# Schedule rework: late stages moved one batch later, weight setup spread over more steps, a hand-ordered drain, and the matching waits and loop bounds

A Trainium2 kernel in raw Bass, reviewed for correctness before it was run.

## The reference

~~~python
import numpy as np
import jax
import jax.numpy as jnp
def _softmax(x, axis=-1):
    return jax.nn.softmax(x, axis=axis)
def _gelu(x):
    return jax.nn.gelu(x, approximate=True)
def _silu(x):
    return jax.nn.silu(x)
def _sigmoid(x):
    return jax.nn.sigmoid(x)
def _layernorm(x, axis=-1, eps=1e-05):
    m = jnp.mean(x, axis=axis, keepdims=True)
    v = jnp.var(x, axis=axis, keepdims=True)
    return (x - m) / jnp.sqrt(v + eps)
def _scatter_add(tgt, idx, src, axis=0):
    return tgt.at[idx].add(src)
def _segment_sum(src, seg, n):
    return jax.ops.segment_sum(src, seg, n)
kernel_name = 'mk_seq_postln_d1_jaxref_r4_9f0d09'
def setup_inputs(seed: int=0):
    np.random.seed(seed)
    _w = jnp.asarray
    def _L0_attn_setup():
        import jax, jax.numpy as jnp
        import numpy as np
        NUM_HEADS = 16
        LORA_SCALE = 32.0 / 8.0
        ROPE_BASE = 10000.0
        def make_sincos(seq_len, dim):
            pos = jnp.arange(seq_len, dtype=jnp.float32)
            i = jnp.arange(0, dim, 2, dtype=jnp.float32) / dim
            theta = pos[:, None] / ROPE_BASE ** i[None, :]
            return (jnp.sin(theta), jnp.cos(theta))
        def apply_rope(x, sin, cos):
            x_even = x[..., 0::2]
            x_odd = x[..., 1::2]
            rot_even = x_even * cos - x_odd * sin
            rot_odd = x_even * sin + x_odd * cos
            return jnp.stack([rot_even, rot_odd], axis=-1).reshape(x.shape)
        key = jax.random.key(seed)
        ks = jax.random.split(key, 9)
        B, T, D, R = (4, 512, 256, 8)
        s = 1.0 / np.sqrt(D)
        return {'query': jax.random.normal(ks[0], (B, T, D), dtype=jnp.float32), 'wq': jax.random.normal(ks[1], (D, D), dtype=jnp.float32) * s, 'wk': jax.random.normal(ks[2], (D, D), dtype=jnp.float32) * s, 'wv': jax.random.normal(ks[3], (D, D), dtype=jnp.float32) * s, 'wo': jax.random.normal(ks[4], (D, D), dtype=jnp.float32) * s, 'Aq': jax.random.normal(ks[5], (D, R), dtype=jnp.float32) * s, 'Bq': jax.random.normal(ks[6], (R, D), dtype=jnp.float32) * 0.01, 'Av': jax.random.normal(ks[7], (D, R), dtype=jnp.float32) * s, 'Bv': jax.random.normal(ks[8], (R, D), dtype=jnp.float32) * 0.01}
    _L0_attn_in = _L0_attn_setup()
    def _L0_ffn_setup():
        import jax, jax.numpy as jnp
        import numpy as np
        D_MODEL = 256
        EXPANSION = 4
        D_HIDDEN = D_MODEL * EXPANSION
        NUM_STAGES = int(np.log2(D_HIDDEN))
        def butterfly(y, weights, dim):
            lead = y.shape[:-1]
            for stage in range(weights.shape[0]):
                s = 2 ** stage
                nb = dim // (2 * s)
                yr = y.reshape(*lead, nb, 2, s)
                a = yr[..., 0, :]
                b = yr[..., 1, :]
                w = weights[stage].reshape(nb, s, 2, 2)
                na = w[..., 0, 0] * a + w[..., 0, 1] * b
                nb2 = w[..., 1, 0] * a + w[..., 1, 1] * b
                y = jnp.stack([na, nb2], axis=-2).reshape(*lead, dim)
            return y
        key = jax.random.key(seed)
        ks = jax.random.split(key, 6)
        B, S = (4, 512)
        x = jax.random.normal(ks[0], (B, S, D_MODEL), jnp.float32)
        W_exp = jax.random.normal(ks[1], (D_MODEL, D_HIDDEN), jnp.float32) * 0.02
        b_exp = jnp.zeros((D_HIDDEN,), jnp.float32)
        up_weights = jax.random.normal(ks[2], (NUM_STAGES, D_HIDDEN // 2, 2, 2), jnp.float32) * 0.02
        up_bias = jnp.zeros((D_HIDDEN,), jnp.float32)
        down_weights = jax.random.normal(ks[3], (NUM_STAGES, D_HIDDEN // 2, 2, 2), jnp.float32) * 0.02
        W_con = jax.random.normal(ks[4], (D_HIDDEN, D_MODEL), jnp.float32) * 0.02
        b_con = jnp.zeros((D_MODEL,), jnp.float32)
        down_bias = jnp.zeros((D_MODEL,), jnp.float32)
        return dict(x=x, W_exp=W_exp, b_exp=b_exp, up_weights=up_weights, up_bias=up_bias, down_weights=down_weights, W_con=W_con, b_con=b_con, down_bias=down_bias)
    _L0_ffn_in = _L0_ffn_setup()
    _d = {'L0_attn_query': _L0_attn_in['query'], 'L0_attn_wq': _L0_attn_in['wq'], 'L0_attn_wk': _L0_attn_in['wk'], 'L0_attn_wv': _L0_attn_in['wv'], 'L0_attn_wo': _L0_attn_in['wo'], 'L0_attn_Aq': _L0_attn_in['Aq'], 'L0_attn_Bq': _L0_attn_in['Bq'], 'L0_attn_Av': _L0_attn_in['Av'], 'L0_attn_Bv': _L0_attn_in['Bv'], 'L0_ffn_W_exp': _L0_ffn_in['W_exp'], 'L0_ffn_b_exp': _L0_ffn_in['b_exp'], 'L0_ffn_up_weights': _L0_ffn_in['up_weights'], 'L0_ffn_up_bias': _L0_ffn_in['up_bias'], 'L0_ffn_down_weights': _L0_ffn_in['down_weights'], 'L0_ffn_W_con': _L0_ffn_in['W_con'], 'L0_ffn_b_con': _L0_ffn_in['b_con'], 'L0_ffn_down_bias': _L0_ffn_in['down_bias']}
    _x0 = _d['L0_attn_query']
    _d['L0_attn_query'] = jax.random.normal(jax.random.fold_in(jax.random.key(seed), 1), (16, 512, 256), dtype=_x0.dtype)
    del _x0
    return _d
def reference(L0_attn_query, L0_attn_wq, L0_attn_wk, L0_attn_wv, L0_attn_wo, L0_attn_Aq, L0_attn_Bq, L0_attn_Av, L0_attn_Bv, L0_ffn_W_exp, L0_ffn_b_exp, L0_ffn_up_weights, L0_ffn_up_bias, L0_ffn_down_weights, L0_ffn_W_con, L0_ffn_b_con, L0_ffn_down_bias):
    def _L0_attn_ref(query, wq, wk, wv, wo, Aq, Bq, Av, Bv):
        import jax, jax.numpy as jnp
        import numpy as np
        NUM_HEADS = 16
        LORA_SCALE = 32.0 / 8.0
        ROPE_BASE = 10000.0
        def make_sincos(seq_len, dim):
            pos = jnp.arange(seq_len, dtype=jnp.float32)
            i = jnp.arange(0, dim, 2, dtype=jnp.float32) / dim
            theta = pos[:, None] / ROPE_BASE ** i[None, :]
            return (jnp.sin(theta), jnp.cos(theta))
        def apply_rope(x, sin, cos):
            x_even = x[..., 0::2]
            x_odd = x[..., 1::2]
            rot_even = x_even * cos - x_odd * sin
            rot_odd = x_even * sin + x_odd * cos
            return jnp.stack([rot_even, rot_odd], axis=-1).reshape(x.shape)
        B, T, D = query.shape
        H = NUM_HEADS
        dh = D // H
        q = query @ wq + query @ Aq @ Bq * LORA_SCALE
        k = query @ wk
        v = query @ wv + query @ Av @ Bv * LORA_SCALE
        def split(x):
            return x.reshape(B, T, H, dh).transpose(0, 2, 1, 3)
        q, k, v = (split(q), split(k), split(v))
        sin, cos = make_sincos(T, dh)
        q = apply_rope(q, sin, cos)
        k = apply_rope(k, sin, cos)
        scores = jnp.einsum('bhqd,bhkd->bhqk', q, k) / jnp.sqrt(jnp.float32(dh))
        causal = jnp.triu(jnp.ones((T, T), dtype=bool), k=1)
        scores = jnp.where(causal[None, None], jnp.float32(-1000000000.0), scores)
        attn = jax.nn.softmax(scores, axis=-1)
        out = jnp.einsum('bhqk,bhkd->bhqd', attn, v)
        out = out.transpose(0, 2, 1, 3).reshape(B, T, D)
        return out @ wo
    def _L0_ffn_ref(x, W_exp, b_exp, up_weights, up_bias, down_weights, W_con, b_con, down_bias):
        import jax, jax.numpy as jnp
        import numpy as np
        D_MODEL = 256
        EXPANSION = 4
        D_HIDDEN = D_MODEL * EXPANSION
        NUM_STAGES = int(np.log2(D_HIDDEN))
        def butterfly(y, weights, dim):
            lead = y.shape[:-1]
            for stage in range(weights.shape[0]):
                s = 2 ** stage
                nb = dim // (2 * s)
                yr = y.reshape(*lead, nb, 2, s)
                a = yr[..., 0, :]
                b = yr[..., 1, :]
                w = weights[stage].reshape(nb, s, 2, 2)
                na = w[..., 0, 0] * a + w[..., 0, 1] * b
                nb2 = w[..., 1, 0] * a + w[..., 1, 1] * b
                y = jnp.stack([na, nb2], axis=-2).reshape(*lead, dim)
            return y
        h = jnp.einsum('bsd,dh->bsh', x, W_exp) + b_exp
        h = butterfly(h, up_weights, D_HIDDEN)
        h = jax.nn.gelu(h + up_bias, approximate=False)
        h = butterfly(h, down_weights, D_HIDDEN)
        y = jnp.einsum('bsh,hd->bsd', h, W_con) + b_con
        return y + down_bias
    x = L0_attn_query
    x = _layernorm(x + _L0_attn_ref(x, L0_attn_wq, L0_attn_wk, L0_attn_wv, L0_attn_wo, L0_attn_Aq, L0_attn_Bq, L0_attn_Av, L0_attn_Bv), axis=-1)
    x = _layernorm(x + _L0_ffn_ref(x, L0_ffn_W_exp, L0_ffn_b_exp, L0_ffn_up_weights, L0_ffn_up_bias, L0_ffn_down_weights, L0_ffn_W_con, L0_ffn_b_con, L0_ffn_down_bias), axis=-1)
    return x
_drawn_inputs = setup_inputs
def setup_inputs(seed=0):
    import zlib
    import numpy as np
    out = dict(_drawn_inputs(seed))
    spreads = {'L0_ffn_b_exp': (0.0, 0.1),
     'L0_ffn_up_bias': (0.0, 0.1),
     'L0_ffn_b_con': (0.0, 0.1),
     'L0_ffn_down_bias': (0.0, 0.1)}
    factors = {'L0_attn_Aq': 3.421, 'L0_attn_Bq': 3.472, 'L0_attn_Av': 3.265, 'L0_attn_Bv': 3.17}
    for name, (base, spread) in spreads.items():
        noise = np.random.default_rng([zlib.crc32(name.encode()), seed]).standard_normal(out[name].shape)
        drawn = base * np.exp(spread * noise) if base else spread * noise
        out[name] = jnp.asarray(drawn.astype(out[name].dtype))
    for name, factor in factors.items():
        out[name] = (out[name] * factor).astype(out[name].dtype)
    return out
~~~

## The kernel before

This version passed the check below.

Parts that the change does not touch are left out, as marked.

~~~python
import concourse.bass as bass
from concourse import mybir
from contextlib import ExitStack
FP32 = mybir.dt.float32
BF16 = mybir.dt.bfloat16
F32R = mybir.dt.float32r
ALU = mybir.AluOpType
ACT = mybir.ActivationFunctionType
AX = mybir.AxisListType
B, T, D = 16, 512, 256
H, DH = 16, 16
HID = 1024
P = 128
NT = T // P
KD = D // P
NHT = HID // P
GH = 4
NG = H // GH
UG = 5
NU = NG * UG
LEAD = 8
R = 8
HP = H // 2
GP = GH // 2
ROWS = P // 2
NK = 3 * DH
NM = 2
EPS = 1e-5
LORA = 4.0
SCALE = 0.25
STAGES_IN = 7
STAGES_X = 3
NPAIR = HID // 2
DMA = 16
def spread(when, kind, first, per):
    return [(when, first + k, kind, sum(per[:k]), c) for k, c in enumerate(per)]
SETUP_UNITS = (
    [(-1, 6, "BU", 0, STAGES_IN - 1), (-1, 9, "EL", 0, 2), (-1, 6, "BD", 0, STAGES_IN - 1)] +
    spread(0, "UM", 0, [2] * 4) + [(0, 4, "ZL", 0, 1)] +
    spread(0, "XU", 4, [1] * 12) + [(0, 15, "XB", 0, 1)] + spread(0, "UT", 16, [1] * 4) +
    spread(1, "XD", 0, [1] * 12) + spread(1, "DM", 12, [3, 3, 2]))
def steps(i, static):
    out = []
    def put(kind, b, n=0, top=B):
        if not static or 0 <= b < top:
            out.append((kind, b, n))
    def setup(when, kind, n=0):
        if static and i == when:
            out.append((kind, 0, n))
    front = {0: [("QK", i + 1, 1)], 1: [("W1", i - 2, 7)], 2: [("QK", i + 1, 2), ("MT", i, 1)],
             3: [("PV", i - 1, 3)], 4: [("QK", i + 1, 3)], 5: [("W2B", i - 2, 0)], 6: [("W2B", i - 2, 1)],
             7: [("W2B", i - 2, 2), ("MT", i, 2)], 8: [("PV", i, 0)], 9: [("W2", i - 2, 3)],
             10: [("WO", i - 1, 0)], 11: [("WO", i - 1, 1)], 12: [("V", i + 1, 0), ("MT", i, 3)],
             13: [("PV", i, 1)], 14: [("XT", i - 1, 0), ("XT", i - 1, 1)], 15: [("W1", i - 1, 0)],
             16: [("W1", i - 1, 2)], 17: [("W1", i - 1, 4), ("MT", i + 1, 0)], 18: [("PV", i, 2)],
             19: [("QK", i + 2, 0)]}
    back = {0: [("W1", i - 2, 6)], 4: [("W2", i - 2, 0)], 5: [("W2", i - 2, 1)], 6: [("W2", i - 2, 2)],
            9: [("W2B", i - 2, 3)], 14: [("V", i + 1, 1)], 15: [("W1", i - 1, 1)], 16: [("W1", i - 1, 3)],
            17: [("W1", i - 1, 5)]}
    if static and i == -1:
        front[0] = [("QK", 0, 0), ("QK", 0, 1)]
        front[7], front[12], back[14] = [("V", 0, 0), ("V", 0, 1)], [], []
    after = {"MT": "MOUT", "W2B": "W2E", "PV": "OE"}
    def gemms(table, t):
        for kind, b, n in table.get(t, ()):
# ... lines 66 to 68 left out
    for t in range(NU):
# ... lines 70 to 141 left out
        if t == 11:
            put("LNS", i - 1, 0)
            put("XTL", i + 2, 0, B + 1)
        if t == 15:
            put("XHI", i + 2, 0, B + 1)
            put("FILL", i + 1, 2)
        if t == 16:
            put("XLO", i + 2, 0, B + 1)
        if t == 18:
            put("OUT", i - 2)
        if t == 19:
            put("ON", i, 0)
        put("SEL", i, t)
        for when, at, kind, n, count in SETUP_UNITS:
            if t == at:
                for k in range(n, n + count):
                    setup(when, kind, k)
    return out
ST_BANK = [m % 4 for m in range(2 * NU)]
ST_BEFORE = [max(k - 2 * NU * (k >= m) for k in range(2 * NU) if ST_BANK[k] == ST_BANK[m])
             for m in range(2 * NU)]
PER = {"PV": NG, "QK": 4, "V": 2, "MT": NG, "WO": 2, "XT": KD, "W1": NHT, "W2": NT, "UM": NHT, "UT": 4, "DM": NHT}
SHARED = [(kind, b - 5, n) for kind, b, n in steps(5, True) if kind in PER]
BANK = {(kind, n): k % 2 for k, (kind, _, n) in enumerate(SHARED)}
BANK.update({(kind, n): n % 2 for kind in ("UM", "UT", "DM") for n in range(PER[kind])})
BANK.update({(kind, n): BANK["W2", n] for kind in ("W2B", "W2E") for n in range(NT)})
BANK.update({("OE", n): BANK["PV", n] for n in range(NG)})
def layer(nc, xT_d, x_d, wqk_d, wv_d, lora_d, wo_d, wexpT_d, upin_d, dnin_d, wx_d, bx_d, wcon_d,
          bout_d, cs_d, ident_d, mask_d, out_d):
    ctx = ExitStack()
    with ctx:
        def sb(name, shape, dt=FP32):
            return ctx.enter_context(nc.sbuf_tensor(name, shape, dt))
        def pb(name, shape, dt=FP32):
            return ctx.enter_context(nc.psum_tensor(name, shape, dt))
        def sem(name):
            return ctx.enter_context(nc.semaphore(name))
# ... lines 179 to 223 left out
        with ExitStack() as before_w2:
            win_dn = before_w2.enter_context(nc.sbuf_tensor("win_dn", [P, 2, HID], FP32))
            tmp_x = before_w2.enter_context(nc.sbuf_tensor("tmp_x", [P, 2, D], FP32))
# ... lines 227 to 247 left out
        qk_scr = nc.dram_tensor("qk_scr", (B, 2, 3, DH, H, T), FP32, kind="Internal").ap()
        o_scr = nc.dram_tensor("o_scr", (B, NG, P, T), FP32, kind="Internal").ap()
        m_scr = nc.dram_tensor("m_scr", (B, NG, NM * GH * NT, P), FP32, kind="Internal").ap()
        r_scr = nc.dram_tensor("r_scr", (B, 2, 8, T), FP32, kind="Internal").ap()
# ... lines 252 to 270 left out
        pw1 = [sem("ln1_pow"), sem("ln2_pow")]
        lnd = [sem("ln1_done"), sem("ln2_done")]
        x1b_done, gelu_done, out_sent = sem("x1b_done"), sem("gelu_done"), sem("out_sent")
        c_in, wx_in, c_ready = sem("c_in"), sem("wx_in"), sem("c_ready")
        w_in = [sem("wqk_in"), sem("wv_in")]
        lo_in, cs_in, wz_in = sem("lora_in"), sem("cos_in"), sem("w_con_in")
        we_in = [sem(f"w_exp{k}_in") for k in range(2)]
        lora_mm, lora_add = sem("lora_mm"), sem("lora_add")
        win_in = [[sem(f"{w}_w{half}_in") for half in range(2)] for w in ("up", "down")]
        bf = [sem("up_stage"), sem("down_stage")]
        bx = [sem("up_cross"), sem("down_cross")]
        bt = [sem("up_products"), sem("down_products")]
        bb = sem("bias_stage")
        w_hi, w_lo = sem("w_hi"), sem("w_lo")
        w1h_done = sem("w1_hi_done")
        pool_c, scaled = sem("pool_c"), sem("cross_scaled")
        passed = {nc.sync: sem("sp_passed"), nc.vector: sem("dve_passed"), nc.gpsimd: sem("pool_passed")}
        FILLN = 4 * DMA
        QKN = 6 * DMA
        N_WX = 2
        block = ctx.enter_context(nc.Block())
        def each(eng, one):
            for i in (-1, 0, 1, 2):
                for s in steps(i, True):
                    one(s)
            with eng.Fori(3, B - 1) as i:
                for s in steps(i, False):
                    one(s)
            for i in (B - 1, B, B + 1):
                for s in steps(i, True):
                    one(s)
        def rotates_on(b):
            return nc.vector if isinstance(b, int) and b == 0 else nc.gpsimd
        def rotate(eng, b, n):
            eng.wait_ge(evac["QK"], 4 * b + 2 * n + 2)
            if n == 0:
                wait(eng, qk_out, QKN * b)
            eng.tensor_tensor(rot[:, n, 0, :], rope_in[:, 0, :], rope_in[:, 2, :], ALU.subtract)
            eng.tensor_tensor(rot[:, n, 1, :], rope_in[:, 1, :], rope_in[:, 3, :], ALU.add)\
                .then_inc(rope_done, 1)
        def rot_low(eng, b, n):
            eng.wait_ge(high_done, 2 * b + n + 1)
            eng.tensor_tensor(rot[:, n, :, :], rot[:, n, :, :], rot_hi[:, n, :, :].bitcast(FP32),
                              ALU.subtract).then_inc(low_done, 1)
        def x_low(eng, b):
            eng.wait_ge(xh_done, b + 1)
            eng.tensor_tensor(xT_lo[:, :, :], xT[:, :, :], xT_hi[:, :, :].bitcast(FP32),
                              ALU.subtract).then_inc(xl_done, 1)
        def wait(eng, s, value):
            if isinstance(value, int) and value <= 0:
                return
            eng.wait_ge(s, value)
        def hold(eng, s, value):
            if isinstance(value, int):
                wait(eng, s, value)
            else:
                eng.wait_ge(s, value)
                eng.sem_inc(passed[eng], 1)
        @block.sync
        def _(sp):
            sp.dma_start(lora, lora_d).then_inc(lo_in, DMA)
            sp.dma_start(xT[:, :, :], xT_d[0, :, :].rearrange("(k p) t -> p k t", p=P))\
              .then_inc(xT_in, DMA)
            sp.dma_start(cs[:, :, :], cs_d).then_inc(cs_in, DMA)
            sp.dma_start(ident[:, :], ident_d).then_inc(c_in, DMA)
            sp.dma_start(mask, mask_d).then_inc(c_in, DMA)
            sp.dma_start(wo[:, :, :], wo_d.rearrange("(k p) c -> p k c", p=P)).then_inc(c_in, DMA)
            sp.dma_start(w_x[:, :, :, :, :], wx_d).then_inc(wx_in, DMA)
            sp.dma_start(b_x[:, :, :], bx_d).then_inc(wx_in, DMA)
            sp.dma_start(b_out, bout_d.partition_broadcast(P)).then_inc(c_in, DMA)
            def one(step):
                kind, b, n = step
                if kind == "XTL":
                    hold(sp, xl_done, b)
                    hold(sp, on_done, 2 * b - 4)
                    sp.dma_start(xT[:, :, :], xT_d[b, :, :].rearrange("(k p) t -> p k t", p=P))\
                      .then_inc(xT_in, DMA)
                elif kind == "XRES":
                    hold(sp, x1b_done, 2 * b - 1 + n)
                    if isinstance(b, int) and b == 0:
                        sp.wait_ge(done["UT"], 4)
                    rows = x_d[b, 2 * n * P:2 * (n + 1) * P, :]
                    sp.dma_start(x_res[:, 2 * n:2 * n + 2, :], rows.rearrange("(a p) c -> p a c", p=P))\
                      .then_inc(xres_in[n], DMA)
                elif kind == "EL":
                    sp.wait_ge(bf[0], STAGES_IN - 1)
                    sp.dma_start(half_up[n][:, :, :],
                                 wexpT_d[n * NPAIR:(n + 1) * NPAIR, :].rearrange("(b p) c -> p b c", p=P))\
                      .then_inc(we_in[n], DMA)
                elif kind == "ZL":
                    sp.wait_ge(done["UM"], NHT)
                    sp.dma_start(ga[:, 0:NHT * D].rearrange("p (b c) -> p b c", b=NHT),
                                 wcon_d.rearrange("(b p) c -> p b c", p=P)).then_inc(wz_in, DMA)
# ... lines 364 to 385 left out
                elif kind == "MOUT":
                    hold(sp, evac["MT"], NG * b + n + 1)
                    sp.dma_start(m_scr[b, n, :, :], m_row[:, :]).then_inc(mrow_out, DMA)
                elif kind == "MROW":
                    hold(sp, mrow_out, DMA * (NG * b + n + 1))
                    for r in range(2):
                        sp.dma_start(q_st[ROWS * r + NK:ROWS * r + NK + NM, GP * n:GP * n + GP, :].bitcast(FP32),
                                     m_scr[b, n, GH * NT * r:GH * NT * (r + 1), :]
                                     .rearrange("(a x t) q -> a x (t q)", a=NM, x=GP)).then_inc(mrow_in, DMA)
                elif kind == "RAW":
                    hold(sp, evac["PV"], NG * b + n + 1)
                    sp.dma_start(o_scr[b, n, :, :], o_raw[:, :]).then_inc(raw_out, DMA)
                elif kind == "SMOC":
                    hold(sp, raw_out, DMA * (NG * b + 2 * n + 2))
                    hold(sp, done["WO"], 2 * b)
                    hold(sp, on_done, 2 * b + n)
                    both = o_scr[b, 2 * n:2 * n + 2, :, :].rearrange("g (h r) t -> (g h) r t", h=GH)
                    sp.dma_start(s_m[:, :], both[:, DH, :].rearrange("h (c t) -> h c t", c=8))\
                      .then_inc(sm_in, DMA)
                    sp.dma_start(o_c[:, n, :], both[:, 0:DH, :]).then_inc(oc_in, DMA)
                elif kind == "REC":
                    hold(sp, rcp_done, 2 * b + n + 1)
                    sp.dma_start(r_scr[b, n, :, :].rearrange("h (c t) -> (h c) t", c=8), r_m[:, :])\
                      .then_inc(rec_out, DMA)
                elif kind == "RB":
                    hold(sp, rec_out, DMA * (2 * b + n + 1))
                    hold(sp, on_done, 2 * b)
                    if n == 0:
                        hold(sp, xl_done, min(b + 3, B + 1) if isinstance(b, int) else b + 3)
                    sp.dma_start(r_b[:, n, :],
                                 r_scr[b, n, :, :].unsqueeze(1).broadcast_to([8, DH, T]))\
                      .then_inc(rb_in, DMA)
                elif kind == "OUT":
                    hold(sp, lnd[1], 2 * (b + 1))
                    sp.dma_start(out_d[b, :, :].rearrange("(a p) c -> p a c", p=P), y[:, :, :])\
                      .then_inc(out_sent, DMA)
            each(sp, one)
            sp.wait_ge(out_sent, DMA * B)
        @block.tensor
        def _(pe):
            pe.wait_ge(lo_in, DMA)
            for n in range(2 * KD):
                w, k = n // KD, n % KD
                pe.matmul(ps_lora[n], lora[:, w, k * P:(k + 1) * P], lora[:, 2 + w, :],
                          start=True, stop=True).then_inc(lora_mm, 1)
            pe.wait_ge(lora_add, KD)
            pe.wait_ge(w_lo, 1)
# ... lines 433 to 440 left out
            def evacuated(kind, b, n):
                if kind == "W1":
                    wait(pe, evac_w1[n % 2], NHT // 2 * b + n // 2 + 1)
                else:
                    wait(pe, evac[kind], PER[kind] * b + n + 1)
            def one(step):
                kind, b, n = step
                pm = ps_m[:, BANK[kind, n], :] if (kind, n) in BANK else None
# ... lines 449 to 452 left out
                if kind == "QK":
                    pe.wait_ge(xl_done, b + 1)
                    mm = mm3(pm,
                             [[w[:, k, n * P:(n + 1) * P] for k in range(KD)] for w in (wqk_hi, wqk_lo)],
# ... lines 457 to 506 left out
                elif kind == "ST":
# ... lines 508 to 523 left out
                    elif u % 2 == 0:
                        for r in range(2):
                            t_mm(r, 0, u // 2, 0, True).then_inc(st_done, 1)
                    else:
                        for r in range(2):
# ... lines 529 to 534 left out
                elif kind == "PV":
                    pe.wait_ge(vcopy, b + 1)
                    pe.wait_ge(mask_done, NU * b + UG * n + UG)
                    for c, (kt, q0, off) in enumerate(((0, 0, 0), (1, P, T + P), (3, 3 * P, T), (2, 2 * P, None))):
                        for j in range(GH):
                            src = pT[:, n % 2, j, off:off + T - q0] if off is not None else \
                                pT[:, n % 2, GH, T * (j % 2) + 2 * P * (j // 2):T * (j % 2) + 2 * P * (j // 2 + 1)]
                            mm = pe.matmul(pm[32 * j:32 * j + 32, q0:T],
                                           v_aug[:, kt, GH * n + j, :], src,
                                           start=(c == 0), stop=(c == 3), skip_group_check=True)
                    mm.then_inc(done["PV"], 1)
                elif kind == "WO":
                    pe.wait_ge(on_done, 2 * b + 2)
                    for j in range(2):
                        t = 2 * n + j
                        for k in range(KD):
                            mm = pe.matmul(pm[:, j * D:(j + 1) * D], o_c[:, k, t * P:(t + 1) * P],
                                           wo[:, k, :], start=(k == 0), stop=(k == KD - 1))
                    mm.then_inc(done["WO"], 1)
                elif kind == "XT":
                    pe.wait_ge(lnd[0], 2 * (b + 1))
                    for t in range(NT):
                        mm = pe.transpose(pm[:, t * P:(t + 1) * P], x_res[:, t, n * P:(n + 1) * P],
                                          ident[:, :])
                    mm.then_inc(done["XT"], 1)
                elif kind == "W1":
                    if n == 0:
                        pe.wait_ge(evac["XT"], 2 * b + 2)
                    mm = mm3(pm,
                             [[w[:, k, n * P:(n + 1) * P] for k in range(KD)] for w in (w1_hi, w1_lo)],
                             [[x[:, k, :] for k in range(KD)] for x in (x1T_hi, x1T_lo)])
                    mm.then_inc(done["W1"], 1)
                elif kind in ("W2", "W2B"):
                    half = int(kind == "W2B")
# ... lines 569 to 572 left out
                    if half:
                        mm.then_inc(done["W2"], 1)
                elif kind == "UM":
                    if n == 0:
                        pe.wait_ge(bf[0], STAGES_IN - 1)
                        pe.wait_ge(wx_in, DMA * N_WX)
                    if n % 4 == 0:
                        pe.wait_ge(we_in[n // 4], DMA)
                    m_up = mat[0][(STAGES_IN - 1) % 2][:, n * P:(n + 1) * P]
                    pe.matmul(pm[:, 0:D], m_up, tile_up[n], start=True, stop=True)
                    pe.matmul(pm[:, D:D + 1], m_up, b_x[:, 0, n:n + 1], start=False, stop=True,
                              skip_group_check=True).then_inc(done["UM"], 1)
                elif kind == "UT":
                    if n == 0:
                        pe.wait_ge(bx[0], 12 * 2)
                    k, half = n // 2, n % 2
                    for t in range(4):
                        mm = pe.transpose(pm[:, t * P:(t + 1) * P],
                                          tile_up[4 * half + t][:, k * P:(k + 1) * P], ident[:, :])
                    mm.then_inc(done["UT"], 1)
                elif kind == "DM":
                    if n == 0:
                        pe.wait_ge(bf[1], STAGES_IN - 1)
                        pe.wait_ge(bx[1], 12 * 2)
                    pe.matmul(pm[:, 0:D], mat[1][(STAGES_IN - 1) % 2][:, n * P:(n + 1) * P], tile_dn[n],
                              start=True, stop=True).then_inc(done["DM"], 1)
            for i in (-1, 0, 1, 2):
                for s in steps(i, True):
                    one(s)
            with pe.Fori(3, B - 1) as i:
                for kind, b, n in SHARED[-2:]:
                    last[BANK[kind, n]] = (kind, b + i - 1, n)
                for s in steps(i, False):
                    one(s)
            for kind, b, n in SHARED[-2:]:
                last[BANK[kind, n]] = (kind, b + B - 2, n)
            for i in (B - 1, B, B + 1):
                for s in steps(i, True):
                    one(s)
        @block.scalar
        def _(act):
            act.dma_start(wqk, wqk_d.rearrange("(k p) c -> p k c", p=P)).then_inc(w_in[0], DMA)
            act.dma_start(wv, wv_d.rearrange("(k p) c -> p k c", p=P)).then_inc(w_in[1], DMA)
            act.wait_ge(xT_in, DMA)
            act.activation(xT_hi[:, :, :], xT[:, :, :], ACT.Copy).then_inc(xh_done, 1)
            for half, cols in enumerate((slice(0, HID - NHT * 2), slice(HID - NHT * 2, 2 * HID - NHT * 2))):
                act.dma_start(win[0][half][:, 0:cols.stop - cols.start], upin_d[:, cols])\
                   .then_inc(win_in[0][half], DMA)
            act.wait_ge(lora_add, KD)
            act.activation(wqk_hi[:, :, :], wqk, ACT.Copy).then_inc(w_hi, 1)
            act.wait_ge(lora_add, 2 * KD)
            act.activation(wv_hi[:, :, :], wv, ACT.Copy).then_inc(w_hi, 1)
            def one(step):
                kind, b, n = step
                pm = ps_m[:, BANK[kind, n], :] if (kind, n) in BANK else None
                if kind == "ST":
                    g, u = n // UG, n % UG
                    if u == 0:
                        wait(act, done["PV"], NG * b + g - 1)
                    for r in range(2):
                        slot, half = (u, r) if u == GH else (2 * (u // 2) + r, u % 2)
# ... lines 634 to 637 left out
                elif kind == "OE":
                    act.wait_ge(done["PV"], NG * b + n + 1)
                    wait(act, raw_out, DMA * (NG * b + n))
                    act.activation(o_raw[:, :], pm, ACT.Copy).then_inc(evac["PV"], 1)
                elif kind == "V":
                    act.wait_ge(done["V"], 2 * b + n + 1)
# ... lines 644 to 646 left out
                elif kind == "VC":
                    wait(act, done["PV"], NG * b)
                    act.wait_ge(evac["V"], 2 * b + 2)
                    act.wait_ge(pool_c, 1)
                    act.activation(v_aug[:, :, :, 0:DH],
                                   v_new[:, :, :].rearrange("p a (h d) -> p a h d", h=H), ACT.Copy)\
# ... lines 653 to 656 left out
                elif kind == "XT":
                    act.wait_ge(done["XT"], 2 * b + n + 1)
                    wait(act, done["W2"], NT * b)
                    act.activation(x1T_hi[:, n, :], pm, ACT.Copy).then_inc(x1h_done, 1)
                elif kind == "UT":
                    k, half = n // 2, n % 2
                    act.wait_ge(done["UT"], n + 1)
                    act.activation(w1_hi[:, k, T * half:T * (half + 1)], pm, ACT.Copy)\
                       .then_inc(w1h_done, 1)
                elif kind == "UM":
                    act.wait_ge(done["UM"], n + 1)
                    act.activation(b_x[:, 0, n:n + 1], pm[:, D:D + 1], ACT.Copy).then_inc(bb, 1)
                    act.activation(tile_up[n], pm[:, 0:D], ACT.Copy).then_inc(evac["UM"], 1)
                elif kind == "DM":
                    act.wait_ge(done["DM"], n + 1)
                    act.activation(w2[:, n, :], pm[:, 0:D], ACT.Copy).then_inc(evac["DM"], 1)
                elif kind in ("XU", "XD"):
                    k = int(kind == "XD")
                    first, second, st, p = pair((tile_up, tile_dn)[k], k, n)
                    if n:
                        act.wait_ge(bx[k], 2 * n)
                    elif k:
                        act.wait_ge(wz_in, DMA)
                        act.wait_ge(bx[0], 12 * 2)
                    else:
                        act.wait_ge(evac["UM"], NHT)
                    for x, tile in enumerate((second, first)):
                        act.activation(tmp_x[:, x, :], tile, ACT.Copy,
                                       scale=w_x[:, k, st, 1 + x, p:p + 1]).then_inc(bt[k], 1)
                elif kind == "XHI":
                    act.wait_ge(xT_in, DMA * (b + 1))
# ... lines 688 to 690 left out
                elif kind == "W1" and n % 2 == 0:
                    act.wait_ge(done["W1"], NHT * b + n + 1)
                    act.activation(gact[:, n, :], pm, ACT.Identity, bias=gbias[:, n:n + 1])\
                       .then_inc(evac_w1[0], 1)
# ... lines 695 to 701 left out
        def _(dve):
            dve.memset(m_pad[:, :].bitcast(FP32), 0.0)
            def lora_in(n):
# ... lines 705 to 707 left out
                dve.scalar_tensor_tensor(out=dst, in0=ps_lora[n], scalar=LORA, in1=dst,
                                         op0=ALU.mult, op1=ALU.add).then_inc(lora_add, 1)
            for n in range(KD):
                lora_in(n)
            dve.wait_ge(xh_done, 1)
            dve.tensor_tensor(xT_lo[:, :, :], xT[:, :, :], xT_hi[:, :, :].bitcast(FP32), ALU.subtract)\
               .then_inc(xl_done, 1)
            dve.wait_ge(w_hi, 1)
            dve.tensor_tensor(wqk_lo[:, :, :], wqk, wqk_hi[:, :, :].bitcast(FP32), ALU.subtract).then_inc(w_lo, 1)
# ... lines 717 to 720 left out
            dve.wait_ge(c_in, DMA * 4)
            dve.tensor_tensor(bias_out[:, :], b_out[:, 1, :], b_out[:, 0, :], ALU.add).then_inc(c_ready, 1)
            for r in range(2):
                rows = slice(ROWS * r, ROWS * (r + 1))
# ... lines 725 to 728 left out
            def one(step):
# ... lines 730 to 769 left out
                elif kind == "XT":
                    dve.wait_ge(x1h_done, 2 * b + n + 1)
                    dve.tensor_tensor(x1T_lo[:, n, :], pm, x1T_hi[:, n, :].bitcast(FP32),
                                      ALU.subtract).then_inc(evac["XT"], 1)
                elif kind == "RCP":
                    dve.wait_ge(sm_in, DMA * (2 * b + n + 1))
                    wait(dve, rec_out, DMA * (2 * b + n))
                    dve.reciprocal(r_m[:, :], s_m[:, :]).then_inc(rcp_done, 1)
                elif kind == "WO":
                    dve.wait_ge(done["WO"], 2 * b + n + 1)
                    dve.wait_ge(xres_in[n], DMA * (b + 1))
                    rows = x_res[:, 2 * n:2 * n + 2, :].rearrange("p a c -> p (a c)")
                    dve.tensor_tensor(rows, pm, rows, ALU.add).then_inc(evac["WO"], 1)
                elif kind == "W1" and n % 2:
                    dve.wait_ge(done["W1"], NHT * b + n + 1)
                    dve.tensor_scalar(gact[:, n, :], pm, gbias[:, n:n + 1], None, ALU.add)\
                       .then_inc(evac_w1[1], 1)
                elif kind == "W2E":
                    dve.wait_ge(done["W2"], NT * b + n + 1)
                    dve.wait_ge(x1b_done, 2 * b + n // 2 + 1)
                    dve.tensor_tensor(y[:, n, :], pm[:, 0:D], y[:, n, :], ALU.add)\
                       .then_inc(evac["W2"], 1)
                elif kind == "LNS":
                    ln, half = n // 2, n % 2
# ... lines 794 to 798 left out
                elif kind == "LNA":
# ... lines 800 to 803 left out
                    dve.wait_ge(mv2[n], b + 1)
                    dve.tensor_scalar(ve[:, n, :], mv[:, n, :, 1], EPS, None, ALU.add)\
                       .then_inc(ve1[n], 1)
                elif kind == "LNB":
                    ln, half = n // 2, n % 2
                    src = (x_res, y)[ln]
                    dve.wait_ge(pw1[ln], b + 1)
                    for t in (2 * half, 2 * half + 1):
                        ins = dve.tensor_scalar(src[:, t, :], src[:, t, :], mv[:, ln, t, 0:1],
                                                rstd[:, ln, t:t + 1], ALU.subtract, ALU.mult)
                    ins.then_inc(lnd[ln], 1)
                elif kind == "BU":
                    butterfly_in(dve, 0, n + 1, mat[0], win[0], win_in[0], bf[0])
                elif kind == "UT":
                    k, half = n // 2, n % 2
                    cols = slice(T * half, T * (half + 1))
                    dve.wait_ge(w1h_done, n + 1)
                    dve.tensor_tensor(w1_lo[:, k, cols], pm, w1_hi[:, k, cols].bitcast(FP32),
                                      ALU.subtract).then_inc(evac["UT"], 1)
                elif kind in ("XU", "XD") and n % 2 == 0:
                    k = int(kind == "XD")
                    first, second, st, p = pair((tile_up, tile_dn)[k], k, n)
                    dve.wait_ge(bt[k], 2 * (n + 1))
                    for x, tile in enumerate((first, second)):
                        dve.scalar_tensor_tensor(out=tile, in0=tile, scalar=w_x[:, k, st, 3 * x, p:p + 1],
                                                 in1=tmp_x[:, x, :], op0=ALU.mult, op1=ALU.add)\
                           .then_inc(bx[k], 1)
                elif kind == "XB":
                    dve.wait_ge(bb, NHT)
                    c = NHT
                    for st in range(STAGES_X):
                        pairs = b_x[:, 0, :].rearrange("p (n x k) -> p n x k", x=2, k=2 ** st)
                        for half in range(2):
                            for x in range(2):
                                w = w_x[:, 0, st, 2 * half + x, :].rearrange("p (n k) -> p n k", k=2 ** st)
                                o = b_t[:, half, :] if x == 0 else b_u[:, half, :]
                                dve.tensor_tensor(o.rearrange("p (n k) -> p n k", k=2 ** st),
                                                  pairs[:, :, x, :], w, ALU.mult).then_inc(bb, 1)
                                c += 1
                        dve.wait_ge(bb, c)
                        for half in range(2):
                            dve.tensor_tensor(pairs[:, :, half, :],
                                              b_t[:, half, :].rearrange("p (n k) -> p n k", k=2 ** st),
                                              b_u[:, half, :].rearrange("p (n k) -> p n k", k=2 ** st),
                                              ALU.add).then_inc(bb, 1)
                            c += 1
                        dve.wait_ge(bb, c)
                    dve.tensor_tensor(gbias[:, :], b_x[:, 1, :], b_x[:, 0, :], ALU.add).then_inc(c_ready, 1)
                    dve.wait_ge(c_ready, 4)
            each(dve, one)
        @block.gpsimd
        def _(pool):
            pool.memset(mhalf[:, :], -0.5)
            pool.memset(k_st[:, :, :].bitcast(FP32), 1.0).then_inc(ones, 1)
            pool.memset(v_aug[:, :, :, :], 1.0).then_inc(pool_c, 1)
            for half, cols in enumerate((slice(0, HID - NHT * 2), slice(HID - NHT * 2, 2 * HID - NHT * 2))):
                pool.dma_start(win[1][half][:, 0:cols.stop - cols.start], dnin_d[:, cols])\
                    .then_inc(win_in[1][half], DMA)
            def one(step):
# ... lines 863 to 881 left out
                elif kind == "ROPE" and rotates_on(b) == nc.gpsimd:
                    rotate(pool, b, n)
                elif kind == "ON":
                    pool.wait_ge(rb_in, DMA * (2 * b + n + 1))
                    pool.wait_ge(oc_in, DMA * (2 * b + n + 1))
                    pool.tensor_tensor(o_c[:, n, :], o_c[:, n, :], r_b[:, n, :], ALU.mult)\
                        .then_inc(on_done, 1)
                elif kind == "LNA":
                    pool.wait_ge(ve1[n], b + 1)
                    pool.tensor_tensor(rstd[:, n, :], ve[:, n, :], mhalf[:, :], ALU.pow)\
                        .then_inc(pw1[n], 1)
                elif kind == "BIAS":
                    pool.wait_ge(done["XT"], KD * (b + 1))
                    pool.wait_ge(c_ready, 3)
                    wait(pool, out_sent, DMA * b)
                    half = slice(2 * n, 2 * n + 2)
                    pool.tensor_tensor(y[:, half, :], x_res[:, half, :],
                                       bias_out[:, :].unsqueeze(1).broadcast_to([P, 2, D]), ALU.add)\
                        .then_inc(x1b_done, 1)
                elif kind in ("XU", "XD") and n % 2:
                    k = int(kind == "XD")
                    first, second, st, p = pair((tile_up, tile_dn)[k], k, n)
                    pool.wait_ge(bt[k], 2 * (n + 1))
                    for x, tile in enumerate((first, second)):
                        pool.tensor_tensor(tile, tile, w_x[:, k, st, 3 * x, p:p + 1].broadcast_to([P, D]), ALU.mult)\
                            .then_inc(scaled, 1)
                    pool.wait_ge(scaled, 12 * k + n + 1)
                    for x, tile in enumerate((first, second)):
                        pool.tensor_tensor(tile, tile, tmp_x[:, x, :], ALU.add).then_inc(bx[k], 1)
                elif kind == "BD":
                    butterfly_in(pool, 1, n + 1, mat[1], win[1], win_in[1], bf[1])
            each(pool, one)
def butterfly_in(eng, which, m, mat, w, w_in, count):
    size = NHT * 2 ** m
    def table(st):
        if st == STAGES_IN - 1:
            return w[1][:, 0:2 * NHT * 2 ** st]
        return w[0][:, NHT * (2 ** (st + 1) - 2):NHT * (2 ** (st + 2) - 2)]
    if m == 1:
        eng.wait_ge(w_in[0], DMA)
        paths = table(0)
    else:
        eng.wait_ge(count, m - 1)
        paths = mat[(m - 1) % 2][:, 0:size]
    if m == STAGES_IN - 1:
        eng.wait_ge(w_in[1], DMA)
    if which == 0:
        k = 2 ** m
# ... lines 930 to 932 left out
    else:
        dst, wv = (x.rearrange("p (k o) -> p k o", o=2) for x in (mat[m % 2][:, 0:2 * size], table(m)))
        src = paths.unsqueeze(2).broadcast_to([P, size, 2])
    eng.tensor_tensor(dst, src, wv, ALU.mult).then_inc(count, 1)
def pair(tiles, k, n):
    st, p = (n // 4, STAGES_X - 1 - n // 4)[k], n % 4
    size = 2 ** st
    a = (p // size) * 2 * size + p % size
    return tiles[a], tiles[a + size], st, p
def kernel(**inputs):
# ... lines 943 to 996 left out
    for name in arrays:
        arrays[name] = np.ascontiguousarray(arrays[name])
        a = arrays[name]
        args.append(nc.dram_tensor(f"in_{name}", a.shape, mybir.dt.from_np(a.dtype), kind="ExternalInput").ap())
    args.append(nc.dram_tensor("out_0", (B, T, D), FP32, kind="ExternalOutput").ap())
# ... lines 1002 to 1005 left out
~~~

## The change

The change gives the attention-output and feed-forward stages one more batch of slack by shifting every kind in `LATE` back one step, so the butterfly weight setup can be spread over steps -1 to 2 without stalling the pipeline. The multiply-adds of the cross-stage butterflies run wholly on the Vector engine, and the down butterfly moves into step 1 on GpSimd. The last two generic steps become an explicit `drain()` list that interleaves the remaining batches. `SMOC` now waits for the reciprocal that reads `s_m`, which lets the next half's sums be fetched earlier.

~~~diff
--- before.py
+++ after.py
@@ -34,15 +34,20 @@
 DMA = 16
 def spread(when, kind, first, per):
     return [(when, first + k, kind, sum(per[:k]), c) for k, c in enumerate(per)]
 SETUP_UNITS = (
-    [(-1, 6, "BU", 0, STAGES_IN - 1), (-1, 9, "EL", 0, 2), (-1, 6, "BD", 0, STAGES_IN - 1)] +
-    spread(0, "UM", 0, [2] * 4) + [(0, 4, "ZL", 0, 1)] +
-    spread(0, "XU", 4, [1] * 12) + [(0, 15, "XB", 0, 1)] + spread(0, "UT", 16, [1] * 4) +
-    spread(1, "XD", 0, [1] * 12) + spread(1, "DM", 12, [3, 3, 2]))
+    [(-1, 6, "BU", 0, STAGES_IN - 1), (-1, 12, "EL", 0, 2)] +
+    spread(0, "UM", 4, [2] * 4) + [(0, 8, "ZL", 0, 1)] + spread(0, "XU", 8, [1] * 12) +
+    [(1, 0, "XB", 0, 1)] + spread(1, "UT", 1, [1] * 4) +
+    [(1, 2 * k + 1, "BD", k, 1) for k in range(STAGES_IN - 1)] +
+    spread(1, "XD", 6, [1] * 12) + spread(2, "DM", 6, [2] * 4))
+LATE = ("SMOC", "RCP", "REC", "RB", "ON", "XRES", "WO", "LNS", "LNA", "LNB", "XT", "W1", "GE", "W2", "W2B", "W2E",
+        "BIAS", "OUT")
 def steps(i, static):
     out = []
     def put(kind, b, n=0, top=B):
+        if kind in LATE:
+            b = b - 1
         if not static or 0 <= b < top:
             out.append((kind, b, n))
     def setup(when, kind, n=0):
         if static and i == when:
@@ -156,8 +161,32 @@
             if t == at:
                 for k in range(n, n + count):
                     setup(when, kind, k)
     return out
+def drain():
+    x, y, z = B - 3, B - 2, B - 1
+    def ffn2(b, n):
+        return [("W2", b, n), ("W2B", b, n), ("W2E", b, n)]
+    def ffn2_pair(b):
+        return [("W2", b, 0), ("W2", b, 1), ("W2B", b, 0), ("W2E", b, 0), ("W2B", b, 1), ("W2E", b, 1), ("LNS", b, 2)]
+    def norm(b):
+        return [("WO", b, 0), ("WO", b, 1), ("LNS", b, 0), ("LNS", b, 1), ("LNA", b, 0), ("LNB", b, 0), ("LNB", b, 1)]
+    return (
+        [("SMOC", y, 1), ("BIAS", x, 0), ("W1", x, 6), ("BIAS", x, 1), ("W1", x, 7), ("GE", x, 1),
+         ("PV", z, 3), ("OE", z, 3), ("RAW", z, 3), ("XRES", y, 0), ("XRES", y, 1), ("RCP", y, 1), ("REC", y, 1),
+         ("RB", y, 1)] + ffn2_pair(x) + [("ON", y, 1)] +
+        norm(y) + ffn2(x, 2) + ffn2(x, 3) + [("LNS", x, 3), ("SMOC", z, 0)] +
+        [("XT", y, 0), ("XT", y, 1), ("LNA", x, 1), ("W1", y, 0), ("W1", y, 1), ("LNB", x, 2), ("LNB", x, 3),
+         ("OUT", x, 0), ("W1", y, 2), ("W1", y, 3), ("RCP", z, 0), ("REC", z, 0), ("SMOC", z, 1),
+         ("BIAS", y, 0), ("BIAS", y, 1), ("W1", y, 4), ("W1", y, 5), ("GE", y, 0), ("RB", z, 0),
+         ("XRES", z, 0), ("XRES", z, 1), ("RCP", z, 1), ("REC", z, 1), ("W1", y, 6), ("W1", y, 7), ("GE", y, 1),
+         ("ON", z, 0), ("RB", z, 1), ("ON", z, 1)] +
+        ffn2_pair(y) + norm(z) + ffn2(y, 2) + ffn2(y, 3) + [("LNS", y, 3)] +
+        [("XT", z, 0), ("XT", z, 1), ("LNA", y, 1), ("W1", z, 0), ("W1", z, 1), ("LNB", y, 2), ("LNB", y, 3),
+         ("OUT", y, 0), ("W1", z, 2), ("W1", z, 3), ("W1", z, 4), ("W1", z, 5), ("GE", z, 0),
+         ("BIAS", z, 0), ("BIAS", z, 1), ("W1", z, 6), ("W1", z, 7), ("GE", z, 1)] +
+        ffn2_pair(z) + ffn2(z, 2) + ffn2(z, 3) +
+        [("LNS", z, 3), ("LNA", z, 1), ("LNB", z, 2), ("LNB", z, 3), ("OUT", z, 0)])
 ST_BANK = [m % 4 for m in range(2 * NU)]
 ST_BEFORE = [max(k - 2 * NU * (k >= m) for k in range(2 * NU) if ST_BANK[k] == ST_BANK[m])
              for m in range(2 * NU)]
 PER = {"PV": NG, "QK": 4, "V": 2, "MT": NG, "WO": 2, "XT": KD, "W1": NHT, "W2": NT, "UM": NHT, "UT": 4, "DM": NHT}
@@ -282,24 +311,23 @@
         bt = [sem("up_products"), sem("down_products")]
         bb = sem("bias_stage")
         w_hi, w_lo = sem("w_hi"), sem("w_lo")
         w1h_done = sem("w1_hi_done")
-        pool_c, scaled = sem("pool_c"), sem("cross_scaled")
+        pool_c = sem("pool_c")
         passed = {nc.sync: sem("sp_passed"), nc.vector: sem("dve_passed"), nc.gpsimd: sem("pool_passed")}
         FILLN = 4 * DMA
         QKN = 6 * DMA
         N_WX = 2
         block = ctx.enter_context(nc.Block())
         def each(eng, one):
-            for i in (-1, 0, 1, 2):
+            for i in (-1, 0, 1, 2, 3):
                 for s in steps(i, True):
                     one(s)
-            with eng.Fori(3, B - 1) as i:
+            with eng.Fori(4, B - 1) as i:
                 for s in steps(i, False):
                     one(s)
-            for i in (B - 1, B, B + 1):
-                for s in steps(i, True):
-                    one(s)
+            for s in steps(B - 1, True) + drain():
+                one(s)
         def rotates_on(b):
             return nc.vector if isinstance(b, int) and b == 0 else nc.gpsimd
         def rotate(eng, b, n):
             eng.wait_ge(evac["QK"], 4 * b + 2 * n + 2)
@@ -341,9 +369,9 @@
             def one(step):
                 kind, b, n = step
                 if kind == "XTL":
                     hold(sp, xl_done, b)
-                    hold(sp, on_done, 2 * b - 4)
+                    hold(sp, on_done, 2 * b - 6)
                     sp.dma_start(xT[:, :, :], xT_d[b, :, :].rearrange("(k p) t -> p k t", p=P))\
                       .then_inc(xT_in, DMA)
                 elif kind == "XRES":
                     hold(sp, x1b_done, 2 * b - 1 + n)
@@ -397,9 +425,9 @@
                     sp.dma_start(o_scr[b, n, :, :], o_raw[:, :]).then_inc(raw_out, DMA)
                 elif kind == "SMOC":
                     hold(sp, raw_out, DMA * (NG * b + 2 * n + 2))
                     hold(sp, done["WO"], 2 * b)
-                    hold(sp, on_done, 2 * b + n)
+                    hold(sp, rcp_done, 2 * b + n)
                     both = o_scr[b, 2 * n:2 * n + 2, :, :].rearrange("g (h r) t -> (g h) r t", h=GH)
                     sp.dma_start(s_m[:, :], both[:, DH, :].rearrange("h (c t) -> h c t", c=8))\
                       .then_inc(sm_in, DMA)
                     sp.dma_start(o_c[:, n, :], both[:, 0:DH, :]).then_inc(oc_in, DMA)
@@ -410,9 +438,9 @@
                 elif kind == "RB":
                     hold(sp, rec_out, DMA * (2 * b + n + 1))
                     hold(sp, on_done, 2 * b)
                     if n == 0:
-                        hold(sp, xl_done, min(b + 3, B + 1) if isinstance(b, int) else b + 3)
+                        hold(sp, xl_done, min(b + 4, B + 1) if isinstance(b, int) else b + 4)
                     sp.dma_start(r_b[:, n, :],
                                  r_scr[b, n, :, :].unsqueeze(1).broadcast_to([8, DH, T]))\
                       .then_inc(rb_in, DMA)
                 elif kind == "OUT":
@@ -595,21 +623,20 @@
                         pe.wait_ge(bf[1], STAGES_IN - 1)
                         pe.wait_ge(bx[1], 12 * 2)
                     pe.matmul(pm[:, 0:D], mat[1][(STAGES_IN - 1) % 2][:, n * P:(n + 1) * P], tile_dn[n],
                               start=True, stop=True).then_inc(done["DM"], 1)
-            for i in (-1, 0, 1, 2):
+            for i in (-1, 0, 1, 2, 3):
                 for s in steps(i, True):
                     one(s)
-            with pe.Fori(3, B - 1) as i:
+            with pe.Fori(4, B - 1) as i:
                 for kind, b, n in SHARED[-2:]:
                     last[BANK[kind, n]] = (kind, b + i - 1, n)
                 for s in steps(i, False):
                     one(s)
             for kind, b, n in SHARED[-2:]:
                 last[BANK[kind, n]] = (kind, b + B - 2, n)
-            for i in (B - 1, B, B + 1):
-                for s in steps(i, True):
-                    one(s)
+            for s in steps(B - 1, True) + drain():
+                one(s)
         @block.scalar
         def _(act):
             act.dma_start(wqk, wqk_d.rearrange("(k p) c -> p k c", p=P)).then_inc(w_in[0], DMA)
             act.dma_start(wv, wv_d.rearrange("(k p) c -> p k c", p=P)).then_inc(w_in[1], DMA)
@@ -819,9 +846,9 @@
                     cols = slice(T * half, T * (half + 1))
                     dve.wait_ge(w1h_done, n + 1)
                     dve.tensor_tensor(w1_lo[:, k, cols], pm, w1_hi[:, k, cols].bitcast(FP32),
                                       ALU.subtract).then_inc(evac["UT"], 1)
-                elif kind in ("XU", "XD") and n % 2 == 0:
+                elif kind in ("XU", "XD"):
                     k = int(kind == "XD")
                     first, second, st, p = pair((tile_up, tile_dn)[k], k, n)
                     dve.wait_ge(bt[k], 2 * (n + 1))
                     for x, tile in enumerate((first, second)):
@@ -897,18 +924,8 @@
                     half = slice(2 * n, 2 * n + 2)
                     pool.tensor_tensor(y[:, half, :], x_res[:, half, :],
                                        bias_out[:, :].unsqueeze(1).broadcast_to([P, 2, D]), ALU.add)\
                         .then_inc(x1b_done, 1)
-                elif kind in ("XU", "XD") and n % 2:
-                    k = int(kind == "XD")
-                    first, second, st, p = pair((tile_up, tile_dn)[k], k, n)
-                    pool.wait_ge(bt[k], 2 * (n + 1))
-                    for x, tile in enumerate((first, second)):
-                        pool.tensor_tensor(tile, tile, w_x[:, k, st, 3 * x, p:p + 1].broadcast_to([P, D]), ALU.mult)\
-                            .then_inc(scaled, 1)
-                    pool.wait_ge(scaled, 12 * k + n + 1)
-                    for x, tile in enumerate((first, second)):
-                        pool.tensor_tensor(tile, tile, tmp_x[:, x, :], ALU.add).then_inc(bx[k], 1)
                 elif kind == "BD":
                     butterfly_in(pool, 1, n + 1, mat[1], win[1], win_in[1], bf[1])
             each(pool, one)
 def butterfly_in(eng, which, m, mat, w, w_in, count):
~~~

## The check

The check is the build for the chip, then a run in the instruction-level simulator with its race detector on. The run must end, and the outputs must be finite and agree with the reference within bounds. The ways it can end:

A. it passes
B. a data race: two accesses to the same memory (SBUF, PSUM or DRAM) that nothing orders, a PSUM bank conflict among them
C. a semaphore race: a wait that different increments can meet, or an increment or clear that is not ordered with a wait and can change what the wait sees
D. deadlock or hang: instructions wait on each other for ever, whether the build finds the cycle, the simulator stops, or the run times out
E. NaN or inf turns up in an output or on the way
F. wrong values: finite, but they differ from the reference by more than the check allows
G. a read of memory that was never written or still holds another tile's data, or an access out of bounds
H. the build refuses the kernel: no space, an operand or instruction that the hardware rules do not allow, or a check of the builder such as low-precision accumulation
I. the chip stops the program with an error

## The review, before the run

**DMA semaphores around SMOC, RB and ON (least trusted).** `SMOC` fills `s_m` (`sm_in`) and `o_c[:, n, :]` (`oc_in`). The old `hold(sp, on_done, 2 * b + n)` made half 1 wait for `ON(b, 0)`, which had itself waited for `oc_in` and `rb_in`. At most one transfer per semaphore was therefore in flight.

The new `hold(sp, rcp_done, 2 * b + n)` proves only that `sm_in` arrived and `s_m` was read. That is enough for the bytes of `s_m`. The bytes of `o_c` are covered by `hold(sp, done["WO"], 2 * b)`. Neither says that the `o_c` transfer of half 0 has completed.

Numbers for z = 15 in the drain:
- Sync-queue order is SMOC(z,0), REC(z,0), SMOC(z,1), RB(z,0), XRES, REC(z,1), RB(z,1).
- `ON(z, 0)` waits `oc_in` >= 16·31 = 496, with 480 from earlier batches.
- `ON(z, 0)` first waits on `rb_in`, whose transfer is issued after SMOC(z,1). Both `o_c` transfers are therefore already issued when the wait for 496 is evaluated.
- Nothing orders the first transfer's completion before the second's increments, so the last 16 counts may be a mix of both.

The Trainium skill's "DMA: Bandwidth & Descriptors" says this directly: two transfers in flight on one semaphore can satisfy a wait before the first has landed, and one issuing queue does not make completions FIFO.

`rb_in` has the same hole. `RB(z, 1)` holds `rec_out` and `on_done >= 2 * b`, which no longer imply that `ON(z, 0)` passed its wait for 496. `XRES(z, 0)` does not help: it depends on `BIAS(y, 0)`, which precedes `ON(z, 0)` on GpSimd.

`SMOC(y, 1)` at the head of the drain is likewise unordered with `ON(y, 0)`. Elsewhere concurrent transfers that are waited for one at a time get separate semaphores (`xres_in[n]`, `we_in[n]`, `win_in[..][half]`), but these two do not.

**Other serial DMA semaphores.**
- `raw_out`: OE waits for the previous RAW before rewriting `o_raw`. Safe.
- `rec_out`: RCP waits `DMA * (2 * b + n)`. Safe.
- `sm_in`: ordered by `rcp_done`. Safe.
- `out_sent`: BIAS waits `DMA * b`. Safe.

**xT against r_b, which appear to share storage.** RB(b,0) waits `xl_done` b+4, and XTL(b+4) waits `on_done` 2b+2. Both offsets moved by one batch, and the `min(..., B + 1)` cap matches the B+1 increments. Safe.

**XU/XD.** ACT adds 2 to `bt` per unit and waits `bx` 2n. DVE waits `bt` 2(n+1) and now adds 2 to `bx` for every n, giving 24 after 12 units, as UT and DM expect. Removing `scaled` leaves no visible waiter.

**Setup order.**
- UM precedes ZL, and XU precedes UT.
- BD and XD finish in step 1, before DM in step 2.
- UT is in step 1, before XRES(0) and W1(0) in step 2. W2(0) first runs in step 3.
- XB precedes XT(0) on DVE, which covers `gbias`.
- Aliases of `mat`, `win` and `tmp_x` are in omitted lines; the visible waits are consistent.

**PSUM banks.** The visible schedule has 30 shared products per step, so parity is kept. W2_0 and W2_1 fall in different banks, so `ffn2_pair` can open both before W2B. `SHARED[-2:]` still gives PV(i-1,2) and QK(i+1,0) at loop entry.

**Drain coverage.** W1(x,6..7), then W1 for y and z, W2 for x, y, z, WO and XT for y and z, and PV(z,3) all match what step B-1 leaves. A missing RAW(z,2) would hang OE(z,3), but its likely slot is t=18. BIAS(y) follows OUT(x), and XT(y) follows W2(x), so no cycle appears.

**Loop.** Trips 4 to 14; the smallest late batch is 1. No negative index.

**Numerics.** Odd cross units now use the fused form already used for even ones. Negligible.

Chances: A 0.27, B 0.09, C 0.50, D 0.08, E 0.01, F 0.02, G 0.02, H 0.01, I 0.00.
Forecast: C.

## The result

The version failed with a semaphore race.

~~~text
SemaphoreRace: Pool (I-7884) waits for semaphore $111 oc_in >= 464, which can be met by SP (I-876) (incremented it to 464) and also by SP (I-891) (incremented it to 480): on hardware the wait may pass after either.
~~~

## The repair

A later version passed the same check. Against the failing version:

~~~diff
--- before.py
+++ after.py
@@ -277,20 +277,21 @@
         qk_scr = nc.dram_tensor("qk_scr", (B, 2, 3, DH, H, T), FP32, kind="Internal").ap()
         o_scr = nc.dram_tensor("o_scr", (B, NG, P, T), FP32, kind="Internal").ap()
         m_scr = nc.dram_tensor("m_scr", (B, NG, NM * GH * NT, P), FP32, kind="Internal").ap()
         r_scr = nc.dram_tensor("r_scr", (B, 2, 8, T), FP32, kind="Internal").ap()
         xT_in = sem("xT_in")
         xres_in = [sem(f"xres{n}_in") for n in range(2)]
         st_done, exp_done, mask_done = sem("st_done"), sem("exp_done"), sem("mask_done")
         s_done, max_done, msplit = sem("s_done"), sem("max_done"), sem("msplit")
         raw_out = sem("raw_out")
-        sm_in, oc_in, rcp_done, rec_out = sem("sm_in"), sem("oc_in"), sem("rcp_done"), sem("rec_out")
-        rb_in, on_done = sem("rb_in"), sem("on_done")
+        sm_in, rcp_done, rec_out = sem("sm_in"), sem("rcp_done"), sem("rec_out")
+        oc_in = [sem(f"oc{n}_in") for n in range(2)]
+        rb_in, on_done = [sem(f"rb{n}_in") for n in range(2)], sem("on_done")
         xh_done, xl_done, x1h_done = sem("xT_hi_done"), sem("xT_lo_done"), sem("x1T_hi_done")
         mrow_out, mrow_in = sem("mrow_out"), sem("mrow_in")
         done = {k: sem(f"{k}_done") for k in PER}
         evac = {k: sem(f"{k}_evac") for k in PER}
         evac_w1 = [sem("W1_evac_act"), sem("W1_evac_dve")]
         rope_done, high_done, low_done = sem("rope_done"), sem("rot_hi_done"), sem("rot_lo_done")
         qk_out, ones = sem("qk_out"), sem("ones")
         fill = [sem(f"fill{g}") for g in range(NG)]
         vcopy = sem("vcopy")
@@ -424,31 +425,31 @@
                     hold(sp, evac["PV"], NG * b + n + 1)
                     sp.dma_start(o_scr[b, n, :, :], o_raw[:, :]).then_inc(raw_out, DMA)
                 elif kind == "SMOC":
                     hold(sp, raw_out, DMA * (NG * b + 2 * n + 2))
                     hold(sp, done["WO"], 2 * b)
                     hold(sp, rcp_done, 2 * b + n)
                     both = o_scr[b, 2 * n:2 * n + 2, :, :].rearrange("g (h r) t -> (g h) r t", h=GH)
                     sp.dma_start(s_m[:, :], both[:, DH, :].rearrange("h (c t) -> h c t", c=8))\
                       .then_inc(sm_in, DMA)
-                    sp.dma_start(o_c[:, n, :], both[:, 0:DH, :]).then_inc(oc_in, DMA)
+                    sp.dma_start(o_c[:, n, :], both[:, 0:DH, :]).then_inc(oc_in[n], DMA)
                 elif kind == "REC":
                     hold(sp, rcp_done, 2 * b + n + 1)
                     sp.dma_start(r_scr[b, n, :, :].rearrange("h (c t) -> (h c) t", c=8), r_m[:, :])\
                       .then_inc(rec_out, DMA)
                 elif kind == "RB":
                     hold(sp, rec_out, DMA * (2 * b + n + 1))
                     hold(sp, on_done, 2 * b)
                     if n == 0:
                         hold(sp, xl_done, min(b + 4, B + 1) if isinstance(b, int) else b + 4)
                     sp.dma_start(r_b[:, n, :],
                                  r_scr[b, n, :, :].unsqueeze(1).broadcast_to([8, DH, T]))\
-                      .then_inc(rb_in, DMA)
+                      .then_inc(rb_in[n], DMA)
                 elif kind == "OUT":
                     hold(sp, lnd[1], 2 * (b + 1))
                     sp.dma_start(out_d[b, :, :].rearrange("(a p) c -> p a c", p=P), y[:, :, :])\
                       .then_inc(out_sent, DMA)
             each(sp, one)
             sp.wait_ge(out_sent, DMA * B)
         @block.tensor
         def _(pe):
             pe.wait_ge(lo_in, DMA)
@@ -903,20 +904,20 @@
                     pool.affine_select(out=v, in_=v, compare_op=ALU.is_ge, fill=0.0, base=0, pattern=pattern,
                                        channel_multiplier=-1).then_inc(mask_done, 1)
                 elif kind == "LOW":
                     rot_low(pool, b, n)
                 elif kind == "XLO":
                     x_low(pool, b)
                 elif kind == "ROPE" and rotates_on(b) == nc.gpsimd:
                     rotate(pool, b, n)
                 elif kind == "ON":
-                    pool.wait_ge(rb_in, DMA * (2 * b + n + 1))
-                    pool.wait_ge(oc_in, DMA * (2 * b + n + 1))
+                    pool.wait_ge(rb_in[n], DMA * (b + 1))
+                    pool.wait_ge(oc_in[n], DMA * (b + 1))
                     pool.tensor_tensor(o_c[:, n, :], o_c[:, n, :], r_b[:, n, :], ALU.mult)\
                         .then_inc(on_done, 1)
                 elif kind == "LNA":
                     pool.wait_ge(ve1[n], b + 1)
                     pool.tensor_tensor(rstd[:, n, :], ve[:, n, :], mhalf[:, :], ALU.pow)\
                         .then_inc(pw1[n], 1)
                 elif kind == "BIAS":
                     pool.wait_ge(done["XT"], KD * (b + 1))
                     pool.wait_ge(c_ready, 3)
~~~

## Why

**The message in numbers.** Each `SMOC` adds 16 to `oc_in`, and `ON` waits for `DMA * (2 * b + n + 1)`. The reported 464 is 16·29, so 2b + n = 28: the waiter is `ON(14, 0)`. The increment to 464 is the `o_c` transfer of `SMOC(14, 0)`. The increment to 480 is that of `SMOC(14, 1)`.

`ON(14, 0)` comes from `put("ON", i, 0)` at t = 19 of the static step 15, because `LATE` takes one from b. `SMOC(14, 1)` is the first entry of `drain()`, `("SMOC", y, 1)`. The list order puts `ON` first, but the two run on Pool and SP, so only semaphores order them.

**What was lost.** Before the change, half 1 had `hold(sp, on_done, 2 * b + n)`. For batch 14 that was `on_done` >= 29, which `ON(14, 0)` raises after passing its own waits. Half 1's increment could therefore never meet half 0's wait.

The new `hold(sp, rcp_done, 2 * b + n)` follows the other transfer of `SMOC`. `RCP` waits on `sm_in` and reads `s_m`, and never looks at `oc_in`. The other two holds do not help:
- `raw_out` >= 16·60 says that batch 14's raw rows are out.
- `done["WO"]` >= 28 says that batch 13's `WO` is finished.

SP may thus issue the second `o_c` transfer while Pool is still before its wait for 464.

**The same weakness elsewhere in the drain.** For batch 15, SP issues `SMOC(z, 1)` before `RB(z, 0)`, and `ON(z, 0)` waits on `rb_in` first. Both `o_c` transfers are issued before the wait for 496 can be reached.

`rb_in` is exposed there too. `RB(15, 1)` holds `on_done` >= 30 and `rec_out` >= 16·32, neither of which needs `ON(15, 0)`. For batch 14 the `rb_in` order survives by chance. `XRES(14, 0)` waits `x1b_done` >= 27 before `RB(14, 1)`, and `BIAS(13, 0)`, which raises it to 27, follows `ON(14, 0)` on Pool. The tool named only `oc_in`; a report on `rb_in` was not run.

**The repair.** `oc_in` becomes two semaphores, raised with `then_inc(oc_in[n], DMA)` and awaited with `pool.wait_ge(oc_in[n], DMA * (b + 1))`. Half 1 can no longer count towards half 0.

Within one half, the next increment comes from `SMOC(b + 1, n)`. It holds `done["WO"]` >= 2(b + 1). `WO(b, n)` waits `on_done` >= 2b + 2, so `ON(b, n)` has already passed. At most one transfer per semaphore is in flight, which is a cure and not a silencing.

The split of `rb_in` does the same for `r_b`, with `hold(sp, on_done, 2 * b)` as the ordering line. It does not act on the printed message, but closes the batch 15 hole above. The rewritten `sm_in, rcp_done, rec_out` line only regroups names.

**Restoring the old hold would not serve (not run).** In the drain SP has `SMOC(z, 1)` before `RB(z, 0)`. `SMOC(z, 1)` would wait for `ON(z, 0)`, which waits for `RB(z, 0)` further down the same SP stream. That is a deadlock.

**Not settled.** The message names batch 14 and no earlier batch. The step lines that place `SMOC`, and other waits that may order SP after Pool in full steps, are left out, so it is open whether earlier batches were ordered by something else.

## On a chip

A count of this kind can do harm in general: the Trainium skill's "DMA: Bandwidth & Descriptors" states that the up to 16 engines of a transfer post their increments separately, so a second transfer's early counts can complete the first one's wait, and it reports stale partitions on trn2 from this. Here, though, `ON` waits `rb_in` before `oc_in`, and SP issues `RB` only after the full `rec_out` of a `REC` that is queued on SP behind that `o_c` transfer, so the `o_c` half has likely landed by then. That this kernel would ever compute on stale data because of it is not shown.

## The review in hindsight

The forecast and the cause were both right. The deciding step was to compare what the old and the new hold of `SMOC` prove: "The new `hold(sp, rcp_done, 2 * b + n)` proves only that `sm_in` arrived and `s_m` was read." Following the two transfers of `SMOC` to separate readers showed that no hold of `SMOC` any longer tied the issue of half 1 to the consumer's wait on `oc_in`.

The worked numbers were for batch 15, while the tool reported batch 14. That pair was also named: "`SMOC(y, 1)` at the head of the drain is likewise unordered with `ON(y, 0)`." The claim that `rb_in` has the same hole holds for batch 15, where it was made. The review rightly dismissed `XRES(z, 0)` there, because `BIAS(y, 0)` precedes `ON(z, 0)` on Pool.

It also kept data safety apart from count safety: `done["WO"]` protects the bytes of `o_c`, yet says nothing about which transfer fills the count.

## What to carry to other kernels

When a wait is weakened to gain overlap, list everything the old wait implied, including that an earlier consumer had already passed its wait on a shared counter. A step that starts two DMAs needs that check for each of their semaphores, since a reader of one need not have waited for the other. If two transfers can now be in flight, give each buffer half its own semaphore, and confirm that the next transfer on that semaphore is held until the last wait has passed. Check hand-ordered tails separately, because an order in the list does not order different engines.
